# A change to a kernel

A Trainium2 kernel in Tile for eight cores. Each change is traced through the code before it is run; then its result is given, and at the end why.

## The inputs

From the reference program:

~~~python
kernel_name = 'mk_conv_preact_d1_conv_nchw256_54c41c'
~~~

The reference program's inputs, by name, type and shape, before any split over the cores:

~~~text
x: bfloat16 [64, 256, 28, 28]
L0_conv_M: bfloat16 [256, 256, 3, 3]
L0_conv_Z: bfloat16 [8, 256, 256, 3, 3]
L0_conv_alpha: bfloat16 [256, 1, 1]
L0_conv_rv: bfloat16 [1, 8]
~~~

## The kernel

This version passes the check below.

~~~python
import ml_dtypes
import numpy as np
from concourse import mybir
from concourse.libnrt import PhysicalAddress, logical_to_physical_core_id
from concourse.replica_groups import get_dma_mask_from_physical
CORES = ("core_a", "core_b", "hbm")
BF = mybir.dt.bfloat16
F32 = mybir.dt.float32
F16 = mybir.dt.float16
ALU = mybir.AluOpType
ACT = mybir.ActivationFunctionType
AX = mybir.AxisListType
GROUPS = [list(range(8))]
SLOTS = 12
GROUP, LAG = 6, 3
ROUNDS = 32
CREDITS = -(-(ROUNDS - SLOTS) // GROUP)
Q = 392
NI = 8
HW = 784
T = 14
W = 28
ORDER = (0, 3, 1, 2)
def input_shard_spec():
    return {
        "x": (CORES, None, None, None),
        "L0_conv_M": (CORES, None, None, None),
        "L0_conv_Z": (None, CORES, None, None, None),
    }
def _tables():
    p = np.arange(96)[:, None]
    c = np.zeros((96, 41), np.float32)
    c[:, 0:32] = p % 32 == np.arange(32)
    c[:, 32:40] = p // 32 == np.arange(8) % 3
    c[64:96, 40] = 1.0
    p = np.arange(128)[:, None]
    g = np.where(p // 8 == np.arange(128) // 8, -1.0, 0.0)
    return c, g.astype(ml_dtypes.bfloat16)
def kernel(tc, ins, outs):
    nc = tc.nc
    x, M, Z = ins["x"], ins["L0_conv_M"], ins["L0_conv_Z"]
    alpha, rv = ins["L0_conv_alpha"], ins["L0_conv_rv"]
    out = outs[0]
    tab_d, neg_d = (nc.inline_tensor(t, name=f"table{k}") for k, t in enumerate(_tables()))
    from contextlib import ExitStack
    with ExitStack() as st:
        const = st.enter_context(tc.sbuf_pool(name="const", bufs=1))
        upool = st.enter_context(tc.sbuf_pool(name="u", bufs=3))
        rpool = st.enter_context(tc.sbuf_pool(name="r", bufs=2))
        tmp = st.enter_context(tc.sbuf_pool(name="tmp", bufs=2))
        opool = st.enter_context(tc.sbuf_pool(name="o", bufs=3))
        psum = st.enter_context(tc.psum_pool(name="ps", bufs=4))
        zt = [const.tile([96, 3, 1152], BF, name=f"zt{ic}") for ic in range(2)]
        xt = [const.tile([128, 2, HW], BF, name=f"x{i}") for i in range(NI)]
        tab = const.tile([96, 41], F32, name="tab")
        neg32 = const.tile([128, 128], F32, name="neg32")
        neg = const.tile([128, 128], BF, name="neg")
        rvb = const.tile([96, 8], BF, name="rvb")
        pk = const.tile([96, 9], F32, name="pk")
        coef = const.tile([96, 3], F32, name="coef")
        rsel = const.tile([96, 3, 32], BF, name="rsel")
        al_b = const.tile([128, 2], BF, name="al_b")
        al = const.tile([128, 2], F32, name="al")
        nal = const.tile([128, 2], F32, name="nal")
        zero = const.tile([128, 512], BF, name="zero")
        gate = const.tile([1, 2], BF, name="gate")
        sg0 = const.tile([128, 1], BF, name="sg0")
        PAIRS = ((0, 3), (1, 2))
        g1 = [const.tile([128, 32, 3], BF, name=f"g1_{ic}") for ic in range(2)]
        gsum = [const.tile([128, 32, 3], BF, name=f"gsum{ic}") for ic in range(2)]
        wmine = [[const.tile([128, 32, 6], BF, name=f"wm{ic}{k}") for k in range(2)] for ic in range(2)]
        wall = [[const.tile([128, 256, 6], BF, name=f"wall{ic}{k}") for k in range(2)] for ic in range(2)]
        slots = [const.tile([128, 7, Q], BF, name=f"slot{k}")
                 for k in range(SLOTS)]
        zf = Z.rearrange("k o i a b -> (k o) (i a b)")
        mf = M.rearrange("o i a b -> o (i a b)")
        def load_x(eng, i):
            eng.dma_start(xt[i][:], x[i].rearrange("(h p) a b -> p h (a b)", p=128))
        st.enter_context(tc.manual_schedule())
        nc.vector.memset(zero[:], 0.0)
        nc.scalar.dma_start(tab[:], tab_d[:])
        for ic in range(2):
            cols = slice(ic * 1152, ic * 1152 + 1152)
            nc.sync.dma_start(zt[ic][:, 0:2, :], zf[0:192, cols].rearrange("(g p) f -> p g f", p=96))
            if ic == 0:
                nc.sync.dma_start(rvb[:], rv[0:1, :].to_broadcast([96, 8]))
            nc.sync.dma_start(zt[ic][0:64, 2, :], zf[192:256, cols])
            nc.sync.dma_start(zt[ic][64:96, 2, :], mf[:, cols])
        nc.sync.dma_start(neg[:], neg_d[:])
        for ic in range(2):
            nc.sync.dma_start(xt[0][:, ic, :], x[0, 128 * ic:128 * ic + 128].rearrange("p a b -> p (a b)"))
        load_x(nc.sync, 1)
        with nc.allow_non_contiguous_dma(reason="two values per partition"):
            nc.sync.dma_start(al_b[:], alpha.rearrange("(h p) a b -> p (h a b)", p=128))
        cc = st.enter_context(tc.collective(
            replica_groups=GROUPS, shared_outs=[w[:] for half in wall for w in half] + [s[:] for s in slots],
            sems=4 + SLOTS + CREDITS))
        nc.scalar.activation(sg0[:], zero[:, 0:1], ACT.Sign)
        warm = psum.tile([128, 512], F32, name="warm", tag="A")
        def keep_warm(n):
            for _ in range(n):
                nc.tensor.matmul(warm[:], zero[:, 0:128], zero[:], start=True, stop=True)
        keep_warm(8)
        nc.vector.tensor_copy(pk[:, 8:9], tab[:, 40:41])
        nc.vector.tensor_tensor(pk[:, 0:8], rvb[:], tab[:, 32:40], op=ALU.mult)
        nc.vector.tensor_reduce(coef[:], pk[:].rearrange("p (g b) -> p g b", b=3), axis=AX.X, op=ALU.add)
        nc.vector.tensor_tensor(rsel[:], tab[:, 0:32].unsqueeze(1).to_broadcast([96, 3, 32]),
                                coef[:].unsqueeze(2).to_broadcast([96, 3, 32]), op=ALU.mult)
        nc.gpsimd.tensor_copy(neg32[:], neg[:])
        def weight_banks():
            return {ky: psum.tile([128, 512], F32, name=f"wps{ky}", tag="B") for ky in (0, 2, 1)}
        def weight_sums(ic, wps, groups):
            for g in groups:
                for ky in (0, 2, 1):
                    for kx in range(3):
                        nc.tensor.matmul(
                            wps[ky][:, kx * 32:kx * 32 + 32],
                            zt[ic][:, g, 3 * ky + kx::9],
                            rsel[:, g, :],
                            start=(g == 0 and kx == 0), stop=(g == 2 and kx == 2), skip_group_check=True,
                        )
        def weight_signs(ic, wps):
            for ky, dst in ((0, wmine[ic][0][:, :, 0:3]), (2, wmine[ic][0][:, :, 3:6]), (1, g1[ic][:])):
                nc.scalar.activation(
                    dst.rearrange("p j k -> p k j"),
                    wps[ky][:, 0:96].rearrange("p (k j) -> p k j", j=32), ACT.Sign)
        def weight_transform(ic):
            (m0, m1) = (w[:] for w in wmine[ic])
            nc.vector.tensor_tensor(gsum[ic][:], m0[:, :, 0:3], m0[:, :, 3:6], op=ALU.add)
            nc.vector.tensor_tensor(gsum[ic][:], gsum[ic][:], g1[ic][:], op=ALU.add)
            nc.vector.tensor_scalar(m1[:, :, 0:3], gsum[ic][:], 0.5, None, op0=ALU.mult)
            nc.vector.tensor_tensor(m1[:, :, 3:6], m1[:, :, 0:3], g1[ic][:], op=ALU.subtract)
        def gather(ic, k):
            sem = cc.sems[2 * ic + k]
            inc = cc.remote_dma_broadcast_einops(
                wall[ic][k][:].rearrange("p (r j) c -> p r (j c)", r=8),
                wmine[ic][k][:].rearrange("p j c -> p (j c)"),
                remote_sem=sem, repeat="R p f -> S p R f")
            cc.wait_inc(sem, inc, acquire=[wall[ic][k][:]])
        def sums_on_pe(i, ic):
            mps = psum.tile([128, 112], F32, name="mps", tag="A")
            for c in range(7):
                nc.tensor.matmul(mps[:], neg[:], xt[i][:, ic, c * 112:c * 112 + 112],
                                 start=(c == 0), stop=(c == 6))
            return mps
        def reduced(nsum, ic, mps):
            nc.vector.tensor_reduce(nsum[:, ic:ic + 1], mps[:], axis=AX.X, op=ALU.add)
        def sums_on_act(i, ic, part):
            junk = rpool.tile([128, HW], BF, name="junk", tag="junk")
            nc.scalar.activation(junk[:], xt[i][:, ic, :], ACT.Copy, accum_out=part[:, ic:ic + 1])
        def signs(i, r, nsum, ic, rows=slice(0, 28)):
            px = slice(W * rows.start, W * rows.stop)
            nc.scalar.activation(r[:, ic, px], xt[i][:, ic, px], ACT.Sign,
                                 bias=nsum[:, ic:ic + 1], scale=float(8 * HW))
        def new_r():
            return rpool.tile([128, 2, HW], BF, name="r")
        def new_u():
            return upool.tile([128, 2, 4, T, W], BF, name="u")
        def transform(r, u, pos, c=slice(0, 2), t0=0, t1=T):
            rr = r[:].rearrange("p c (t e w) -> p c t e w", t=T, e=2)
            ev, od = rr[:, c, :, 0, :], rr[:, c, :, 1, :]
            if pos == 0:
                a = max(t0, 1)
                nc.vector.tensor_tensor(u[:, c, 0, a:t1], od[:, :, a - 1:t1 - 1], od[:, :, a:t1], op=ALU.subtract)
                if t0 == 0:
                    nc.vector.tensor_scalar(u[:, c, 0, 0], od[:, :, 0], -1.0, None, op0=ALU.mult)
            elif pos == 3:
                b = min(t1, T - 1)
                nc.vector.tensor_tensor(u[:, c, 3, t0:b], ev[:, :, t0 + 1:b + 1], ev[:, :, t0:b], op=ALU.subtract)
                if t1 == T:
                    nc.vector.tensor_scalar(u[:, c, 3, T - 1], ev[:, :, T - 1], -1.0, None, op0=ALU.mult)
            else:
                nc.vector.tensor_tensor(u[:, c, pos, t0:t1], od[:, :, t0:t1], ev[:, :, t0:t1],
                                        op=ALU.add if pos == 1 else ALU.subtract)
        spans = {1: (slice(0, W), slice(0, W)), 0: (slice(1, W), slice(0, W - 1)),
                 2: (slice(0, W - 1), slice(1, W))}
        def banks(own=False):
            p1, p0 = psum.tile([128, 2, 256], F32, name="p1", tag="A"), psum.tile([128, 2, 256], F32, name="p0", tag="B")
            if not own:
                return p0, p1, p1, p0
            p2, p3 = psum.tile([128, 2, 256], F32, name="p2", tag="A"), psum.tile([128, 2, 256], F32, name="p3", tag="B")
            return p0, p1, p2, p3
        def matmuls(step, u, acc, pos, ic, start, stop):
            i, oh, t0, m = step
            pair, k = next((p, p.index(pos)) for p in PAIRS if pos in p)
            out_rows = acc[pos][:, k, 0:m * W].rearrange("p (t w) -> p t w", t=m)
            for n, kx in enumerate((1, 0, 2)):
                so, si = spans[kx]
                nc.tensor.matmul(
                    out_rows[:, :, so],
                    wall[ic][pair == (1, 2)][:, 128 * oh:128 * oh + 128, 3 * k + kx],
                    u[:, ic, pos, t0:t0 + m, si],
                    start=start and n == 0, stop=stop and n == 2, skip_group_check=True,
                )
        def conv(step, u, acc, part=None):
            for pos in (1, 2, 0, 3):
                if part is not None and pos == 3:
                    nc.tensor.matmul(acc[0][:, 0, 200:200 + part.shape[1]], neg32[:], part[:], start=True, stop=True)
                for ic in range(2):
                    matmuls(step, u, acc, pos, ic, ic == 0, ic == 1)
        def output(step, acc, order, batch=()):
            i, oh, t0, m = step
            pa, pb = acc[1], acc[0]
            f = m * W
            ot = opool.tile([128, Q], BF, name="ot")
            x_px = xt[i][:, oh, 2 * W * t0:2 * W * t0 + 2 * f]
            x_rows = x_px.rearrange("p (t e w) -> p e t w", t=m, e=2)
            ot_rows = ot[:, 0:2 * f].rearrange("p (t e w) -> p e t w", t=m, e=2)
            t2 = tmp.tile([128, 7, 2, W], F32, name="t2")
            def add(o, pos, scale, rest):
                p = acc[pos][:, pos in (2, 3), 0:f].rearrange("p (t w) -> p t w", t=m)
                nc.vector.scalar_tensor_tensor(o, p, scale[:, oh:oh + 1], rest, op0=ALU.mult, op1=ALU.add)
            if order is not None:
                terms = [(pos, k, nal if (pos, k) == (2, 1) else al) for pos in order
                         for k in {0: (0,), 3: (1,)}.get(pos, (0, 1))]
                rest = [x_rows[:, 0], x_rows[:, 1]]
                left = [3, 3]
                for pos, k, scale in terms:
                    left[k] -= 1
                    o = t2[:, 0:m, k] if left[k] else ot_rows[:, k]
                    add(o, pos, scale, rest[k])
                    rest[k] = o
                return ot
            c12 = tmp.tile([128, 2, 196], F16, name="c12")
            nc.scalar.copy(c12[:, :, 0:f], pa[:, :, 0:f])
            if batch:
                nsum = const.tile([128, 2 * len(batch)], F32, name=f"nsum{batch[0]}")
                nc.scalar.copy(nsum[:], pb[:, 0, 200:200 + 2 * len(batch)])
                for k, j in enumerate(batch):
                    nsums[j] = nsum[:, 2 * k:2 * k + 2]
            sd = tmp.tile([128, 2, 196], F16, name="sd")
            nc.vector.tensor_tensor(sd[:, 0, 0:f], c12[:, 0, 0:f], c12[:, 1, 0:f], op=ALU.add)
            nc.vector.tensor_tensor(sd[:, 1, 0:f], c12[:, 0, 0:f], c12[:, 1, 0:f], op=ALU.subtract)
            sd_rows = sd[:, :, 0:f].rearrange("p e (t w) -> p e t w", t=m)
            pb_rows = pb[:, :, 0:f].rearrange("p e (t w) -> p e t w", t=m)
            nc.vector.tensor_tensor(t2[:, 0:m].rearrange("p t e w -> p e t w"), pb_rows, sd_rows, op=ALU.add)
            nc.vector.scalar_tensor_tensor(
                ot[:, 0:2 * f], t2[:, 0:m].rearrange("p t e w -> p (t e w)"), al[:, oh:oh + 1],
                x_px, op0=ALU.mult, op1=ALU.add)
            return ot
        o5 = out.rearrange("(r i) (h p) a b -> i h p r (a b)", r=8, p=128)
        credits, rounds = [], []
        def deliver(step, ot):
            i, oh, t0, m = step
            n = len(rounds)
            rounds.append(None)
            slot = slots[n % SLOTS]
            f = 2 * W * m
            px = slice(2 * W * t0, 2 * W * t0 + f)
            g, first = divmod(n - SLOTS, GROUP)
            if g >= 0 and first == 0:
                cc.wait_inc(cc.sems[4 + SLOTS + g], credits[g], block_collective=True)
            for arm in tc.SwitchCoreId([mybir.EngineType.Pool, mybir.EngineType.SP], n=256):
                rank = arm.logical % 8
                root = arm.logical - rank
                def phys(r):
                    return logical_to_physical_core_id(root + r, arm.node_id_4, trn_type="TRN2")
                mask = [get_dma_mask_from_physical(phys(r), phys(0)) for r in range(8)]
                if rank:
                    dpa = PhysicalAddress.from_phys(phys(0), node_id=arm.node_id_4)
                    cc.remote_dma(slot[:, rank - 1, 0:f], ot[:, 0:f], remote_sem=cc.sems[4 + n % SLOTS],
                                  pid=dpa.pnc, routing_id=dpa.rid, dma_engine_mask=mask[rank])
                    if 0 < n < 4:
                        nc.sync.dma_start(gate[:], ot[0:1, 0:2])
                        load_x(nc.sync, 4 + n)
                else:
                    if n == 0:
                        for k in range(5, NI):
                            load_x(nc.sync, k)
                    nc.sync.dma_start(o5[i, oh, :, 0, px], ot[:, 0:f])
                    cc.wait_inc(cc.sems[4 + n % SLOTS], sum(bin(m).count("1") for m in mask[1:]), acquire=[slot[:]])
                    nc.sync.dma_start(o5[i, oh, :, 1:8, px], slot[:, :, 0:f])
            g, left = divmod(n - LAG - GROUP + 1, GROUP)
            if left == 0 and 0 <= g < CREDITS:
                free = [slots[k % SLOTS][:] for k in range(GROUP * g, GROUP * g + GROUP)]
                credit = cc.remote_sem_update_broadcast(cc.sems[4 + SLOTS + g], release=free)
                credits.append(credit.ins.remote_sem_inc())
        steps = [(i, oh, t0, 7) for i in range(NI) for t0 in (0, 7) for oh in range(2)]
        acc, rs, us, parts, nsums = {}, {}, {}, {}, {}
        def start(s):
            acc[s] = banks(i_of(s) == NI - 1)
            conv(steps[s], us[steps[s][0]], acc[s], parts.get(s))
        i_of = lambda s: steps[s][0]
        def finish(s):
            deliver(steps[s], output(steps[s], acc[s], (0, 3, 1, 2) if s == 0 else (1, 2, 0, 3) if i_of(s) == NI - 1 else None,
                                    next((b for b in total_at if total_at[b] == s), ())))
        before, behind = {}, {}
        total_at = {}
        def at(table, s, *what):
            table.setdefault(s, []).append(what)
        batches = {(2, 3): (4, (1, 2, 3, 3)), (4, 5, 6, 7): (10, (5, 6, 7, 7, 8, 8, 9, 9))}
        batch_of = {}
        for batch, (total, when) in batches.items():
            total_at[batch] = total
            for k, j in enumerate(batch):
                batch_of[j] = batch
                for ic in range(2):
                    at(before, when[2 * k + ic], "sum", j, ic)
                    at(behind, (total if k == 0 else max(4 * j - 8, total + 2)) + ic, "sign", j, ic)
                for k4, pos in enumerate((1, 2, 0, 3)):
                    at(behind, 5 + k4 // 2 if j == 2 else max(4 * j - 5 + k4, total + 2 + k4 // 2), "u", j, pos)
        sums = {}
        def prepare(what, j, k):
            if what == "sum":
                batch = batch_of[j]
                if (j, k) == (batch[0], 0):
                    sums[batch] = tmp.tile([128, 2 * len(batch)], F32, name="part")
                    parts[total_at[batch]] = sums[batch]
                sums_on_act(j, k, sums[batch][:, 2 * batch.index(j):])
            elif what == "sign":
                if k == 0:
                    rs[j] = new_r()
                signs(j, rs[j], nsums[j], k)
            else:
                if j not in us:
                    us[j] = new_u()
                transform(rs[j], us[j], k)
        rs[0], us[0], rs[1], us[1] = new_r(), new_u(), new_r(), new_u()
        n0, n1 = (const.tile([128, 2], F32, name=f"n{i}") for i in range(2))
        wps = weight_banks()
        weight_sums(0, wps, range(3))
        weight_signs(0, wps)
        gather(0, 0)
        weight_transform(0)
        gather(0, 1)
        wps = weight_banks()
        weight_sums(1, wps, range(2))
        m0 = []
        for ic in range(2):
            keep_warm(1)
            m0.append(sums_on_pe(0, ic))
        weight_sums(1, wps, (2,))
        for ic in range(2):
            reduced(n0, ic, m0[ic])
            signs(0, rs[0], n0, ic, slice(0, 16))
        weight_signs(1, wps)
        gather(1, 0)
        for ic in range(2):
            for pos in ORDER:
                transform(rs[0], us[0], pos, slice(ic, ic + 1), 0, 7)
            if ic == 0:
                weight_transform(1)
                gather(1, 1)
        m1 = [sums_on_pe(1, ic) for ic in range(2)]
        for ic in range(2):
            signs(0, rs[0], n0, ic, slice(16, 28))
        nc.sync.dma_start(gate[:], wmine[1][1][0:1, 0, 4:6])
        for i in (2, 3, 4):
            load_x(nc.sync, i)
        acc[0], acc[1] = banks(), banks()
        for ic in range(2):
            for pair in PAIRS:
                for s in range(2):
                    for pos in pair:
                        matmuls(steps[s], us[0], acc[s], pos, ic, ic == 0 and pos == pair[0], ic == 1 and pos == pair[1])
        for ic in range(2):
            reduced(n1, ic, m1[ic])
            signs(1, rs[1], n1, ic)
        for s in range(len(steps)):
            for one in before.get(s, ()):
                prepare(*one)
            if s == 0:
                for pos in ORDER:
                    transform(rs[0], us[0], pos, t0=7)
                nc.vector.tensor_copy(al[:], al_b[:])
                nc.vector.tensor_scalar(nal[:], al_b[:], -1.0, None, op0=ALU.mult)
            if 1 < s + 1 < len(steps):
                start(s + 1)
            finish(s)
            if s in (0, 1):
                for pos in (1, 2) if s == 0 else (0, 3):
                    transform(rs[1], us[1], pos)
            for one in behind.get(s, ()):
                prepare(*one)
~~~

## The check

Each version is built for the chip and then run in the instruction-level simulator with its race detector on. The run must end, and the outputs must be finite and agree with the reference within bounds. A version can fail by a data race, a semaphore race, a deadlock, NaN or inf, wrong values, a read of memory that it has not written, or a refusal by the build. The simulator fills memory that was never written with NaN and refuses most reads of bytes that still belong to an earlier tile. Tile gives a tile its slot at its first write; tiles of one tag take their slots in the order in which the code first writes them, while other ready work may be reordered; a deadlock over slots is found when the kernel is built. The race detector takes semaphore waits and drains, with what follows from them, as order. Queue order serves between TensorE's matmuls and transposes, except in the row-tile case below; on another engine it does not order a compute instruction's write after an earlier compute instruction's read, whatever the distance. It also counts as data races, when nothing orders them, two engines on one PSUM bank and 32-partition quadrant, reads included; two matmuls from different row tiles of one tiling mode into one bank and quadrant; and two Pool instructions in which different Q7 cores both read or both write the same 16 partitions, the cores being counted from each operand's start partition. A wait on an engine's compute instruction covers its earlier compute instructions. Most reads of SBUF or PSUM bytes last written under another tensor's name are refused, padding included.

## Change 1, to the kernel above

~~~diff
--- before.py
+++ after.py
@@ -15,6 +15,7 @@
 GROUP, LAG = 6, 3
 ROUNDS = 32
 CREDITS = -(-(ROUNDS - SLOTS) // GROUP)
+FLIGHT = 2
 Q = 392
 NI = 8
 HW = 784
@@ -94,7 +95,7 @@
             nc.sync.dma_start(al_b[:], alpha.rearrange("(h p) a b -> p (h a b)", p=128))
         cc = st.enter_context(tc.collective(
             replica_groups=GROUPS, shared_outs=[w[:] for half in wall for w in half] + [s[:] for s in slots],
-            sems=4 + SLOTS + CREDITS))
+            sems=4 + SLOTS + CREDITS + FLIGHT + 1))
         nc.scalar.activation(sg0[:], zero[:, 0:1], ACT.Sign)
         warm = psum.tile([128, 512], F32, name="warm", tag="A")
         def keep_warm(n):
@@ -240,26 +241,34 @@
             return ot
         o5 = out.rearrange("(r i) (h p) a b -> i h p r (a b)", r=8, p=128)
         credits, rounds = [], []
+        done = cc.sems[4 + SLOTS + CREDITS:]
+        def sent(n, mask):
+            cc.wait_inc(done[n % (FLIGHT + 1)], bin(mask).count("1"), acquire_for_writing=[rounds[n][:]],
+                        block_collective=True)
+        def ranks(engines):
+            for arm in tc.SwitchCoreId(engines, n=256):
+                rank = arm.logical % 8
+                root = arm.logical - rank
+                def phys(r):
+                    return logical_to_physical_core_id(root + r, arm.node_id_4, trn_type="TRN2")
+                yield arm, rank, phys, [get_dma_mask_from_physical(phys(r), phys(0)) for r in range(8)]
         def deliver(step, ot):
             i, oh, t0, m = step
             n = len(rounds)
-            rounds.append(None)
+            rounds.append(ot)
             slot = slots[n % SLOTS]
             f = 2 * W * m
             px = slice(2 * W * t0, 2 * W * t0 + f)
             g, first = divmod(n - SLOTS, GROUP)
             if g >= 0 and first == 0:
                 cc.wait_inc(cc.sems[4 + SLOTS + g], credits[g], block_collective=True)
-            for arm in tc.SwitchCoreId([mybir.EngineType.Pool, mybir.EngineType.SP], n=256):
-                rank = arm.logical % 8
-                root = arm.logical - rank
-                def phys(r):
-                    return logical_to_physical_core_id(root + r, arm.node_id_4, trn_type="TRN2")
-                mask = [get_dma_mask_from_physical(phys(r), phys(0)) for r in range(8)]
+            for arm, rank, phys, mask in ranks([mybir.EngineType.Pool, mybir.EngineType.SP]):
                 if rank:
+                    if n >= FLIGHT:
+                        sent(n - FLIGHT, mask[rank])
                     dpa = PhysicalAddress.from_phys(phys(0), node_id=arm.node_id_4)
                     cc.remote_dma(slot[:, rank - 1, 0:f], ot[:, 0:f], remote_sem=cc.sems[4 + n % SLOTS],
-                                  pid=dpa.pnc, routing_id=dpa.rid, dma_engine_mask=mask[rank])
+                                  local_sem=done[n % (FLIGHT + 1)], pid=dpa.pnc, routing_id=dpa.rid, dma_engine_mask=mask[rank])
                     if 0 < n < 4:
                         nc.sync.dma_start(gate[:], ot[0:1, 0:2])
                         load_x(nc.sync, 4 + n)
@@ -372,3 +381,7 @@
                     transform(rs[1], us[1], pos)
             for one in behind.get(s, ()):
                 prepare(*one)
+        for arm, rank, phys, mask in ranks([mybir.EngineType.Pool]):
+            if rank:
+                for n in range(ROUNDS - FLIGHT, ROUNDS):
+                    sent(n, mask[rank])
~~~

### Trace

1. The diff, in order.
   - Hunk 1: `FLIGHT = 2`.
   - Hunk 2: the collective's `sems` grows by `FLIGHT + 1` = 3.
   - Hunk 3: adds `done`, `sent` and the generator `ranks`. `rounds` now holds `ot` tiles (pool `o`, 3 buffers, tag `ot`). In rank 1 to 7 arms, `sent(n - FLIGHT, ...)` comes before `cc.remote_dma`, and the send gains `local_sem=done[n % (FLIGHT + 1)]`.
   - Hunk 4: after the loop, a Pool-only switch calls `sent` for rounds 30 and 31.

2. Semaphore indices. ROUNDS − SLOTS = 20, so CREDITS = ceil(20/6) = 4. The old total was 4 + 12 + 4 = 20 and the new one is 23. Gathers use 0 to 3, slots 4 to 15, credits 16 to 19, and `done = cc.sems[20:]` gives 20, 21 and 22. Does any other line reach these? `cc.sems[4 + n % SLOTS]` stops at 15, and `cc.sems[4 + SLOTS + g]` with g at most 3 stops at 19. The Trainium skill gives 256 hardware semaphores per NeuronCore, of which some are reserved, so three more are a small request. The indices are disjoint.

3. Python scope. `ranks` is a generator around `tc.SwitchCoreId`, and both of its `for` loops run to the end without `break`, so every arm is entered and closed. `phys` reads `root`, which is current while that arm's body runs. `mask` is a list of eight, passed as `mask[rank]`. `sent` uses `rounds`, whose entry n is appended before its use: in `deliver(2)` the argument is 0, and `rounds` has three entries. The names resolve.

4. First trips on a rank 1 core.
   - Round 0: no `sent`; send on `done[0]`.
   - Round 1: send on `done[1]`.
   - Round 2: `sent(0)` waits on `done[0]`, then send on `done[2]`.
   - Round 3: `sent(1)` waits on `done[1]`, then send on `done[0]`.

   Can the send of round 3 raise `done[0]` before the wait for round 0 has been met? That wait stands in round 2 with `block_collective=True`, before both the round 2 and round 3 sends. The same flag holds sends behind credits in the line `cc.wait_inc(cc.sems[4 + SLOTS + g], credits[g], block_collective=True)`. So any one `done` semaphore has one send outstanding. The Trainium skill's DMA page warns that two DMAs in flight sharing a semaphore can satisfy a wait early; three semaphores for at most three issued rounds avoid that.

5. A middle trip and the last. In round 17, `sent(15)` waits on `done[0]`, then the send uses `done[2]`, last used by round 14 and waited on in round 16. In round 31, `sent(29)` waits on `done[2]`, then the send uses `done[1]`, last used by round 28 and waited on in round 30. The tail waits for 30 on `done[0]` and 31 on `done[1]`. Every increment has exactly one matching wait on each sending core, and rank 0 has neither. Nothing is left uncounted.

6. Amount. `sent` waits for `bin(mask).count("1")`. Does the send give that much to its semaphore? On the receiving side rank 0 waits for `sum(bin(m).count("1") for m in mask[1:])`, which means each send adds the bit count of its mask to the remote semaphore, one per engine in the mask. The DMA page of the Trainium skill describes the completion count as a +1 from each participating engine. The same number for the local end fits, but the body of `remote_dma` is not printed. No printed line contradicts it.

7. Reuse of `ot`. Three buffers: tile n sits where tile n − 3 was. Tile 3 is first written in `output` for round 3, after `deliver(2)`, which holds `sent(0)` with `acquire_for_writing=[rounds[0][:]]`. Tile 17 replaces tile 14, acquired in `deliver(16)`. Tile 31 replaces tile 28, acquired in `deliver(30)`. So each acquire is made while its tile still owns its slot, and the Vector write follows it in code order and by release. In ranks 1 to 3 (and the others) rounds 1 to 3 also read `ot` through the `gate` DMA on SP; that is an ordinary tracked read. On rank 0 the reader is the SP store of `ot`, tracked likewise. The write-after-read is closed.

8. Tail acquire. Do tiles 30 and 31 still own their slots at the end? Slots 0 and 1 take no later tile, because round 31 is the last. Tile 29 in slot 2 was already acquired in round 31. No released tile is touched.

9. Can the added waits form a cycle? Credit g is broadcast in `deliver(8 + 6g)` and awaited in `deliver(12 + 6g)`.
   - For g = 0, every sending core reaches the round 8 broadcast after `sent(6)`. Rounds 0 to 11 need no credit, so send 6 completes on its own. Round 12 then waits for credit 0.
   - For g = 1, the broadcast in round 14 lies behind `sent(12)`. Send 12 needs credit 0 only, already broadcast in round 8.
   - For g = 3, the broadcast in round 26 lies behind `sent(24)`, which needs credit 2 from round 20.

   A send's completion does not await rank 0 reading the slot. Each dependency points to an earlier round.

10. Buffers against the wait. Tile n + 1 needs `sent(n − 2)`, placed in `deliver(n)`, which itself needs no `ot` tile beyond tile n. With three buffers, tiles n − 2, n − 1 and n may all be live then. With two there would be a cycle; with `bufs=3` there is none.

11. Engines. `sent` stands in a Pool and SP switch, and at the tail in a Pool-only one. It issues no SP DMA, and `remote_dma` takes the same SBUF operands as before, 392 columns each. PSUM, matmuls and tile sizes are untouched.

12. Weighing. No fault emerged. The riskiest new access is the Vector write of tile n + 1 over the source of send n − 2. It is closed by `sent(n - FLIGHT, mask[rank])` in `deliver(n)`, with semaphore reuse modulo 3 behind it. What stays open is the unprinted local increment, whose printed remote counterpart agrees. The forecast is that the version passes.

Verdict before the run: it passes the check (chance of passing: 82 in 100).

### Result

The version passed the check.

## Why change 1 passed

A near version failed with a semaphore race:

~~~text
concourse.bass_interp.WorkerRaceCondition: Worker process crashed during simulation: 5 (exit code 1), 6 (exit code 1), 7 (exit code 1), 8 (exit code 1)
Worker 5 raised bass_rust.SemaphoreRace: DVE (I-69091) waits for semaphore $121 collective_20_88 >= 16, which can be met by Pool (I-409) (incremented it to 8), Pool (I-1683) (incremented it to 16) and also by Pool (I-409) (incremented it to 8), Pool (I-23178) (incremented it to 24): on hardware the wait may pass after either.
(The other workers' errors are in this exception's `raised`, and on stderr.)
~~~

From that version to this one:

~~~diff
--- before.py
+++ after.py
@@ -96,5 +96,5 @@
         cc = st.enter_context(tc.collective(
             replica_groups=GROUPS, shared_outs=[w[:] for half in wall for w in half] + [s[:] for s in slots],
-            sems=4 + SLOTS + CREDITS + FLIGHT))
+            sems=4 + SLOTS + CREDITS + FLIGHT + 1))
         nc.scalar.activation(sg0[:], zero[:, 0:1], ACT.Sign)
         warm = psum.tile([128, 512], F32, name="warm", tag="A")
@@ -244,5 +244,5 @@
         done = cc.sems[4 + SLOTS + CREDITS:]
         def sent(n, mask):
-            cc.wait_inc(done[n % FLIGHT], bin(mask).count("1"), acquire_for_writing=[rounds[n][:]],
+            cc.wait_inc(done[n % (FLIGHT + 1)], bin(mask).count("1"), acquire_for_writing=[rounds[n][:]],
                         block_collective=True)
         def ranks(engines):
@@ -269,5 +269,5 @@
                     dpa = PhysicalAddress.from_phys(phys(0), node_id=arm.node_id_4)
                     cc.remote_dma(slot[:, rank - 1, 0:f], ot[:, 0:f], remote_sem=cc.sems[4 + n % SLOTS],
-                                  local_sem=done[n % FLIGHT], pid=dpa.pnc, routing_id=dpa.rid, dma_engine_mask=mask[rank])
+                                  local_sem=done[n % (FLIGHT + 1)], pid=dpa.pnc, routing_id=dpa.rid, dma_engine_mask=mask[rank])
                     if 0 < n < 4:
                         nc.sync.dma_start(gate[:], ot[0:1, 0:2])
~~~

The likeliest place to break was the reuse of a local semaphore. `done[n % (FLIGHT + 1)]` gives rounds 0 to 3 the semaphores 0, 1, 2, 0. Round 2 declares `sent(0)` on `done[0]` and then sends on `done[2]`; the next send on `done[0]` is round 3's. With `block_collective=True` the declaration runs as a Pool wait and holds this collective's later sends, and round 3 declares `sent(1)` before its send too. So the wait for round n has been met on Pool, and a further round has passed, before another send raises that semaphore again.

The near version used `done[n % FLIGHT]`. There round 2's send went on `done[0]`, directly after `sent(0)`. Pool was held, but the Vector write of tile 3, which needs the same count through `acquire_for_writing`, was not ordered before that send's increment, and the message implies that the increment was not ordered after all those that the Vector wait counted either. The message shows such a wait: DVE for 16, which I-409 and I-1683 meet, or I-409 and I-23178 (to 24). Each adds 8. The Pool wait does put the next send after the earlier send's count, so one of I-1683 and I-23178 is more likely padding added where the arms join, which that wait need not cover, and the other the next send; neither is stated. The third semaphore separates them: tile 3's write, acquired in round 2, feeds the `ot` that round 3 sends, so it precedes the next increment.

On a chip. No chip run of this version is shown, and a pass in the simulator leaves that open.

The trace in hindsight. The forecast was right. Step 4 decided it with the modulo-3 trips, but only halfway: it tested the Pool wait against later sends. The waiter in the message is DVE, for `acquire_for_writing`. Step 7's reuse of tile n − 3 supplies the missing link, that the Vector write of tile 3 precedes round 3's send, yet no step joins the two. Step 4's "at most three issued rounds" is loose as a reason: round 2's send follows the wait for round 0, so at most two sends are outstanding; it is an upper bound and not false. Step 5's "exactly one matching wait" holds for the `sent` calls but is false as a count of waiters: through `acquire_for_writing` the Vector write of tile n + 3 also waits for the count of send n, for n from 0 to 28. Its "rank 0 has neither" holds only for what that arm declares: where the arms join, rank 0's count is padded up to the other arms' total, and the Vector write after the join waits for it. Neither changes the forecast. Step 6 rested on the unprinted body of `remote_dma`; the pass settles that the local count agrees with the bit count. Step 9's and step 10's absence of a cycle is settled by the run ending.

To carry over. When a blocking wait guards a semaphore that later sends reuse, check every engine that waits for the same count, here the Vector write behind `acquire_for_writing`, and make sure that the next send's increment on that semaphore is ordered after each such wait or after all the increments that the wait counts.
